# A change to a kernel

A Trainium2 kernel in Tile. Each change is traced through the code before it is run; then its result is given, and at the end why.

## The inputs

From the reference program:

~~~python
kernel_name = 'mk_gnn_ffn_d1_gnn_r8_933d51'
~~~

The reference program's inputs, by name, type and shape:

~~~text
x: float32 [1250, 512]
src: int32 [20000]
dst: int32 [20000]
L0_gnn_W_self: float32 [512, 512]
L0_gnn_W_neigh: float32 [512, 512]
L0_gnn_b: float32 [512]
L0_ffn_w_gate: float32 [1408, 512]
L0_ffn_w_up: float32 [1408, 512]
L0_ffn_w_down: float32 [512, 1408]
~~~

## The kernel

This version passes the check below.

~~~python
from contextlib import ExitStack
import concourse.bass as bass
import concourse.tile as tile
from concourse import mybir
from concourse._compat import with_exitstack
from concourse.masks import make_identity
F32 = mybir.dt.float32
F32R = mybir.dt.float32r
FP16 = mybir.dt.float16
BF16 = mybir.dt.bfloat16
I32 = mybir.dt.int32
AF = mybir.ActivationFunctionType
ALU = mybir.AluOpType
AX = mybir.AxisListType
PSUM = bass.MemoryType.PSUM
P = 128
N = 1250
E = 20000
D = 512
F = 1408
KC = D // P
FC = F // P
NT = (N + P - 1) // P
ROWS = [min(P, N - j * P) for j in range(NT)]
NG = NT // 2
RUN = [17] * (NT - 1) + [13]
EC = (E + P - 1) // P
EPAD = E + P * max(RUN)
NONE = 4096
XS = 1024.0
GBUF = 8
OC = 6
PRIO = 1500
WIN_AT = 3
PVS = [9] * FC
PAS = [0, 1, 2, 3, 4, 5, 6, 7, 8, 9, 9]
PVB = [3, 6, 9]
PVP = [4, 5, 6, 7, 8, 9, 9, 9, 9, 9, 9]
PAP = [4, 5, 6, 7, 8, 9, 9, 9, 9, 9, 9]
SINGLE = True
SHIFT = 1
A0, A1, B0, B1 = 0.0, 0.45, 0.5, 0.95
SHS, SHP, SHA = 1.0, 1.0, 1.0
BLOCKS = ((0, 4), (4, 8), (8, 11))
def merged(*streams):
    steps = []
    for n, (s, a, b) in enumerate(streams):
        total, at = sum(c for c, _ in s) or 1.0, 0.0
        for i, (c, f) in enumerate(s):
            steps.append((a + (b - a) * at / total, n, i, c, f))
            at += c
    return [(c, f) for _, _, _, c, f in sorted(steps, key=lambda t: t[:3])]
@with_exitstack
def gnn_ffn(ctx, tc, x, edges, dst_t, w_self, w_neigh, b, w_gate, w_up, w_down, out):
    nc = tc.nc
    V, S, T, G = nc.vector, nc.scalar, nc.tensor, nc.gpsimd
    one = ctx.enter_context(tc.tile_pool(name="one", bufs=1))
    dram = ctx.enter_context(tc.tile_pool(name="dram", bufs=1, space=bass.MemoryType.DRAM))
    w16 = ctx.enter_context(tc.tile_pool(name="w16", bufs=3))
    h4 = ctx.enter_context(tc.tile_pool(name="h4", bufs=8))
    t2 = ctx.enter_context(tc.tile_pool(name="t2", bufs=4))
    q1 = ctx.enter_context(tc.tile_pool(name="q1", bufs=2))
    gp = ctx.enter_context(tc.tile_pool(name="gp", bufs=GBUF))
    ohp = ctx.enter_context(tc.tile_pool(name="ohp", bufs=4))
    x1p = ctx.enter_context(tc.tile_pool(name="x1p", bufs=4))
    xtp = ctx.enter_context(tc.tile_pool(name="xtp", bufs=2))
    f1 = ctx.enter_context(tc.tile_pool(name="f1", bufs=4))
    sm = ctx.enter_context(tc.tile_pool(name="sm", bufs=4))
    ps = ctx.enter_context(tc.tile_pool(name="ps", bufs=8, space=PSUM))
    def t2k(tag="t2k"):
        return t2.tile([P, D], F32, name=tag, tag=tag, bufs=4)
    def raw2():
        return t2.tile([P, 2, D], F32, name="raw", tag="raw", bufs=3)
    def bank(shape, dt=F32, tag="mm"):
        bufs = {"mm": 2, "gate": 3, "agg": 2, "sm": 1}[tag]
        return ps.tile(shape, dt, name="bank_" + tag, tag=tag, bufs=bufs)
    LN_ES = (V, V, V, V, V)
    LNS = ((0,), (1,), (2, 3), (4, 5, 6), (7, 8, 9))
    SUMS = [S] * 8 + [V] * 3
    CW = 4
    CMPS = [V] * FC
    TS = [G] * 3 + [V] * 8
    SCALES = [S, V] * 6
    D_SUM = V
    warm = one.tile([P, 1], F32, name="warm")
    V.memset(warm, 0.0)
    S.activation(warm, warm, AF.Silu)
    dst_i = f1.tile([P, EC], I32, name="dst_i", tag="a")
    identf = one.tile([P, P], F32, name="identf")
    make_identity(nc, identf)
    ident16 = one.tile([P, P], FP16, name="ident16")
    V.tensor_copy(ident16, identf)
    iota_i = f1.tile([P, P], I32, name="iota_i", tag="a")
    G.iota(iota_i, pattern=[[1, P]], base=0, channel_multiplier=0)
    iota16 = one.tile([P, P, OC], FP16, name="iota16")
    V.tensor_copy(iota16, iota_i[:, :, None].to_broadcast([P, P, OC]))
    run_i = one.tile([P, 2], I32, name="run_i")
    G.iota(run_i[:, 0:1], pattern=[[0, 1]], base=0, channel_multiplier=RUN[0])
    G.iota(run_i[:, 1:2], pattern=[[0, 1]], base=0, channel_multiplier=RUN[-1])
    run_f = one.tile([P, 2], F32, name="run_f")
    V.tensor_copy(run_f, run_i)
    ones_f = one.tile([P, P], F32, name="ones_f")
    V.memset(ones_f, 1.0)
    ones16 = one.tile([P, 1], FP16, name="ones16")
    V.memset(ones16, 1.0)
    bias_b = one.tile([P, D], F32, name="bias_b")
    def rsqrt(v, n, e=V, scale=1.0):
        bufs = 4 if n <= 2 else 2
        r = sm.tile([P, n], F32, name="rs_r", tag=f"rs_r{n}", bufs=bufs)
        t = sm.tile([P, n], F32, name="rs_t", tag=f"rs_t{n}", bufs=bufs)
        u = sm.tile([P, n], F32, name="rs_u", tag=f"rs_u{n}", bufs=bufs)
        def square_v(o, q):
            if n == 1 and e is V:
                V.scalar_tensor_tensor(o, q, v, q, ALU.mult, ALU.mult)
            else:
                e.tensor_tensor(o, q, q, ALU.mult)
                e.tensor_tensor(o, o, v, ALU.mult)
        def shifted(o, q, c, m):
            if e is V:
                V.scalar_tensor_tensor(o, q, c, m, ALU.add, ALU.mult)
            else:
                w = q if o is m else o
                e.tensor_scalar(w, q, c, None, ALU.add)
                e.tensor_tensor(o, w, m, ALU.mult)
        V.tensor_scalar(r.bitcast(I32), v.bitcast(I32), -0.5, float(0x5F3759DF), ALU.mult, ALU.add)
        square_v(t, r)
        shifted(u, t, -10.0 / 3, t)
        shifted(r, u, 5.0, r)
        square_v(t, r)
        e.tensor_scalar(u, t, -0.5 * 0.375 ** 3 * scale, 1.5 * 0.375 * scale, ALU.mult, ALU.add)
        e.tensor_tensor(r, r, u, ALU.mult)
        return r
    def stats(mv, xt):
        st = sm.tile([P, 6], F32, name="bn_st", tag="bn_st")
        V.bn_stats(st, xt)
        V.bn_aggr(mv, st)
    def split_r(dst_hi, dst_lo, src, lo_engine=None):
        S.activation(dst_hi, src, AF.Copy)
        (lo_engine or V).tensor_tensor(dst_lo, src, dst_hi.bitcast(F32), ALU.subtract)
    def load_x(j, tag):
        r = ROWS[j]
        pool = {"x1": x1p, "g": gp, "rl": t2}[tag]
        xt = pool.tile([P, D], F32, name=tag, tag=tag)
        if r < P:
            G.memset(xt, 0.0)
        nc.sync.dma_start(xt[:r], x[j * P:j * P + r, :])
        return xt
    deg = one.tile([P, NT], F32, name="deg")
    ed, dl = [], []
    def windows():
        dst_f = f1.tile([P, EC], F32, name="dst_f", tag="a")
        V.tensor_copy(dst_f, dst_i)
        below = one.tile([P, NT], F32, name="below")
        V.memset(below[:, 0:1], 0.0)
        junk = f1.tile([P, EC], F32, name="junk", tag="a")
        for j in range(1, NT):
            V.tensor_scalar(junk, dst_f, float(j * P), None, ALU.is_lt, ALU.add, accum_out=below[:, j:j + 1])
        start_ps = bank([P, NT])
        T.matmul(start_ps, ones_f, below, start=True, stop=True)
        start_i = one.tile([P, NT], I32, name="start_i")
        V.tensor_scalar(start_i[:, 0:NT - 1], start_ps[:, 0:NT - 1], run_f[:, 0:1], None, ALU.add)
        V.tensor_scalar(start_i[:, NT - 1:NT], start_ps[:, NT - 1:NT], run_f[:, 1:2], None, ALU.add)
        for j in range(NT):
            e = one.tile([P, RUN[j], 2], I32, name=f"ed{j}")
            G.indirect_dma_start(
                out=e.rearrange("p r c -> p (r c)"), out_offset=None, in_=edges,
                in_offset=bass.IndirectOffsetOnAxis(ap=start_i[:, j:j + 1], axis=0))
            ed.append(e)
    def local_dst(j):
        d_ = one.tile([P, RUN[j]], FP16, name=f"dl{j}")
        V.tensor_scalar(d_, ed[j][:, :, 1], float(-j * P), None, ALU.add)
        dl.append(d_)
    def load_gnn(w):
        raws = []
        for k in range(0, KC, 2):
            raw = raw2()
            nc.sync.dma_start(raw, w[k * P:(k + 2) * P, :].rearrange("(k p) d -> p k d", p=P))
            raws.append(raw)
        return raws
    wns = w16.tile([P, 2, KC, 2, D], FP16, name="wns", tag="w16")
    wsc = one.tile([P, 2], F32, name="wsc")
    wun = one.tile([P, 2], F32, name="wun")
    def split_gnn(i, raws, ex):
        ssq = sm.tile([P, 2], F32, name="ssq", tag="ssq")
        for h, raw in enumerate(raws):
            S.activation(wns[:, i, 2 * h:2 * h + 2, 0, :].bitcast(BF16), raw, AF.Square, accum_out=ssq[:, h:h + 1])
        f2 = bank([P, 1])
        for h in range(2):
            T.matmul(f2, ones_f, ssq[:, h:h + 1], start=(h == 0), stop=(h == 1))
        c, ic = wsc[:, i:i + 1], wun[:, i:i + 1]
        V.tensor_scalar(c.bitcast(I32), f2.bitcast(I32), -0.5, float(0x5F3759DF + (13 << 23)), ALU.mult, ALU.add)
        V.tensor_scalar(c.bitcast(I32), c.bitcast(I32), 0x7F800000, None, ALU.bitwise_and)
        last = V.tensor_scalar(ic.bitcast(I32), c.bitcast(I32), -1.0, float((254 + ex) << 23), ALU.mult, ALU.add)
        for h, raw in enumerate(raws):
            hi, lo = (wns[:, i, 2 * h:2 * h + 2, q, :] for q in range(2))
            S.activation(hi, raw, AF.Copy, scale=c)
            V.scalar_tensor_tensor(lo, raw, c, hi, ALU.mult, ALU.subtract)
        return [wns[:, i, k] for k in range(KC)], last.ins
    table = dram.tile([NT * P, 2 * D], FP16, name="table")
    base_d = dram.tile([NT * P, D], F32, name="base_d")
    def mm3(acc, xh, xl, wts, ks, last):
        for k in ks:
            T.matmul(acc, xh(k), wts[k][:, 0, :], start=(k == 0), stop=False)
        for k in ks:
            T.matmul(acc, xl(k), wts[k][:, 0, :], start=False, stop=False)
        for k in ks:
            T.matmul(acc, xh(k), wts[k][:, 1, :], start=False, stop=(k == last))
    def transpose4(src, tag):
        tp = bank([P, KC, P], tag=tag)
        for k in range(KC):
            T.transpose(tp[:, k, :], src[:, k * P:(k + 1) * P], identf)
        return tp
    xnt = {}
    def ln1(js, xts, e=V):
        n = len(js)
        mv = sm.tile([P, n, 2], F32, name="l_mv", tag=f"l_mv{n}", bufs=2)
        v = sm.tile([P, n], F32, name="l_v", tag=f"l_v{n}", bufs=2)
        for i in range(n):
            with tc.issue_after(scaled) if js[0] > 1 else ExitStack():
                stats(mv[:, i, :], xts[i])
        V.tensor_scalar(v, mv[:, :, 1], 1e-5, None, ALU.add)
        rs = rsqrt(v, n, e, XS)
        for i, j in enumerate(js):
            xn = t2k()
            V.tensor_scalar(xn, xts[i], mv[:, i, 0:1], rs[:, i:i + 1], ALU.subtract, ALU.mult)
            yield j, xn
    def xn_t(j, xn):
        tp = transpose4(xn, "agg")
        if j % 2 == 0:
            pair = h4.tile([P, 2, 2, KC, P], FP16, name="xh", tag="h4")
            xnt[j], xnt[j + 1] = pair[:, 0], pair[:, 1]
        xh = xnt[j]
        S.activation(xh[:, 0], tp, AF.Copy)
        V.tensor_tensor(xh[:, 1], tp, xh[:, 0], ALU.subtract)
    def product(j, wts):
        xh = xnt[j]
        y = bank([P, D], tag="gate")
        mm3(y, lambda k: xh[:, 0, k, :], lambda k: xh[:, 1, k, :], wts, range(KC), KC - 1)
        return y
    def neigh_part(j, wts):
        y = product(j, wts)
        yt = t2.tile([P, 2 * D], FP16, name="yt", tag="rl")
        a = S.activation(yt[:, 0:D], y, AF.Copy, scale=2.0 ** -12)
        v = V.scalar_tensor_tensor(yt[:, D:2 * D], y, 2.0 ** -12, yt[:, 0:D], ALU.mult, ALU.subtract)
        nc.sync.dma_start(table[j * P:(j + 1) * P, :], yt)
        return a.ins, v.ins
    kept = {}
    def self_part(j, wts):
        acc = product(j, wts)
        bt = t2k("rl" if j < 2 else "t2k")
        V.scalar_tensor_tensor(bt, acc, wun[:, 1:2], bias_b, ALU.mult, ALU.add)
        nc.sync.dma_start(base_d[j * P:(j + 1) * P, :], bt)
        kept[j] = bt
    wgt = one.tile([P, KC, F], FP16, name="wgt")
    wut = one.tile([P, 6, F], FP16, name="wut")
    s_all = one.tile([P, FC, 4, 2], F32, name="s_all")
    th_all = one.tile([P, FC, 8], F32, name="th_all")
    sg = one.tile([P, FC, KC], F32, name="sg")
    su = one.tile([P, FC, 2], F32, name="su")
    rf = one.tile([P, FC, 6], FP16, name="rf")
    rs_all = one.tile([P, FC, 6], F32, name="rs_all")
    wdt = []
    raws = {}
    junk16 = one.tile([P, P], BF16, name="junk16")
    def group_sums(raw, n, s, engine):
        if engine is S:
            for g in range(n):
                S.activation(junk16, raw[:, g], AF.Abs, accum_out=s[:, g:g + 1])
        else:
            V.tensor_reduce(s, raw, AX.X, ALU.add, apply_absolute_value=True)
    def grouped(raw):
        return raw.rearrange("p w (g i) -> p (w g) i", i=P)
    def sums(f, engine):
        group_sums(grouped(raws[f]), 2 * KC, s_all[:, f].rearrange("p a b -> p (a b)"), engine)
    def scales(f0, f1_):
        n = f1_ - f0
        s, th = s_all[:, f0:f1_], th_all[:, f0:f1_]
        sf = s.rearrange("p f a b -> p (f a b)")
        V.tensor_scalar(sf, sf, 1.0 / P, 1e-5, ALU.mult, ALU.add)
        V.tensor_scalar(th.rearrange("p f k -> p (f k)"), sf, 0.5, None, ALU.mult)
        ra = sm.tile([P, FC, 2], F32, name="q_ra", tag="q_ra", bufs=2)[:, 0:n]
        V.reciprocal(ra, s[:, :, 2:4, 0])
        V.tensor_scalar(sg[:, f0:f1_].rearrange("p f (a b) -> p f a b", b=2), s[:, :, 0:2], 1.0 / XS, None, ALU.mult)
        r = sm.tile([P, FC, 2], F32, name="q_r", tag="q_r", bufs=2)[:, 0:n]
        e = sm.tile([P, FC, 2], F32, name="q_e", tag="q_e", bufs=2)[:, 0:n]
        V.tensor_tensor(r, s[:, :, 2:4, 1], ra, ALU.mult)
        V.tensor_scalar(e, r, 1.0, None, ALU.max)
        V.tensor_scalar(e.bitcast(I32), e.bitcast(I32), 0x7F800000, None, ALU.bitwise_and)
        V.scalar_tensor_tensor(su[:, f0:f1_], e, 1.0 / (XS * XS), s[:, :, 2:4, 0], ALU.mult, ALU.mult)
        c = rs_all[:, f0:f1_, 0:4:2]
        q = rs_all[:, f0:f1_, 1:4:2]
        V.tensor_scalar(c.bitcast(I32), e.bitcast(I32), -1.0, float(264 << 23), ALU.mult, ALU.add)
        V.tensor_tensor(r, r, c, ALU.mult)
        V.tensor_copy(rf[:, f0:f1_, 0:4:2], c)
        V.tensor_copy(rf[:, f0:f1_, 1:4:2], r)
        V.tensor_copy(q, rf[:, f0:f1_, 1:4:2])
        V.tensor_tensor(rs_all[:, f0:f1_, 4:6], r, q, ALU.subtract)
        V.tensor_copy(rf[:, f0:f1_, 4:6], rs_all[:, f0:f1_, 4:6])
    def codes(raw, n, th, cmp_engine=V, t_engine=V):
        t = q1.tile([P, 2 * KC, P], FP16, name="q_t", tag="q_t")[:, 0:n]
        c = q1.tile([P, 2 * KC, P], FP16, name="q_c", tag="q_c")[:, 0:n]
        S.activation(t, raw, AF.Sign)
        S.activation(raw, raw, AF.Abs)
        for h in ((0, n),) if CW >= n else ((0, CW), (CW, n)):
            q = slice(*h)
            cmp_engine.tensor_tensor(c[:, q], raw[:, q], th[:, q].to_broadcast([P, h[1] - h[0], P]), ALU.is_gt)
        t_engine.tensor_tensor(t, t, c, ALU.mult)
        return t
    def prep_gate_up(f, cmp_engine=V, t_engine=V, scale_engine=V):
        fs = slice(f * P, (f + 1) * P)
        t = codes(grouped(raws.pop(f)), 2 * KC, th_all[:, f, :, None], cmp_engine, t_engine)
        nc.sync.dma_start(wgt[:, :, fs], t[:, 0:KC], transpose=True)
        w = q1.tile([P, 6, P], FP16, name="q_w", tag="q_w")
        if scale_engine is S:
            for i in range(6):
                S.activation(w[:, i], t[:, KC + (i if i < 4 else 2 * i - 7)], AF.Copy, scale=rs_all[:, f, i:i + 1])
        else:
            V.tensor_tensor(w[:, 0:4], t[:, KC:], rf[:, f, 0:4, None].to_broadcast([P, 4, P]), ALU.mult)
            V.tensor_tensor(w[:, 4:6], t[:, KC + 1::2], rf[:, f, 4:6, None].to_broadcast([P, 2, P]), ALU.mult)
        nc.sync.dma_start(wut[:, :, fs], w, transpose=True)
    DC = [(0, 4), (4, 4), (8, 3)]
    def prep_down(c, o2):
        f0, n = DC[c]
        rt = raw2()
        raw = rt.rearrange("p o d -> p (o d)")[:, 0:2 * n * P]
        nc.sync.dma_start(raw.rearrange("p (o d) -> p o d", o=2),
                          w_down[2 * o2 * P:(2 * o2 + 2) * P, f0 * P:(f0 + n) * P].rearrange("(o p) d -> p o d", p=P))
        raw = raw.rearrange("p (g i) -> p g i", i=P)
        s = sm.tile([P, 2 * KC], F32, name="q_s", tag="q_s")[:, 0:2 * n]
        th = sm.tile([P, 2 * KC], F32, name="q_th", tag="q_th")[:, 0:2 * n]
        group_sums(raw, 2 * n, s, D_SUM)
        V.tensor_scalar(s, s, 1.0 / P, 1e-5, ALU.mult, ALU.add)
        V.tensor_scalar(th, s, 0.5, None, ALU.mult)
        t = codes(raw, 2 * n, th[:, :, None])
        for g in range(2 * n):
            S.activation(raw[:, g], t[:, g], AF.Copy, scale=s[:, g:g + 1])
        if o2 == 0:
            wt = w16.tile([P, KC, 2, D], F32R, name="wt", tag="w16")
            wdt.extend(wt[:, k] for k in range(n))
            wds.append(wt)
        for i in range(2):
            o = 2 * o2 + i
            tp = bank([P, n, P])
            for g in range(n):
                T.transpose(tp[:, g, :], raw[:, i * n + g, :], identf)
            os_ = slice(o * P, (o + 1) * P)
            split_r(wds[c][:, 0:n, 0, os_], wds[c][:, 0:n, 1, os_], tp)
    wds = []
    def onehot(dcols, n):
        oh = ohp.tile([P, P, OC], FP16, name="oh", tag="oh")
        V.tensor_tensor(oh[:, :, 0:n], iota16[:, :, 0:n], dcols[:, None, :].to_broadcast([P, P, n]), ALU.is_equal)
        return oh
    def gather(idx):
        g = gp.tile([P, 2 * D], FP16, name="g", tag="g")
        G.indirect_dma_start(out=g, out_offset=None, in_=table[:, :],
                             in_offset=bass.IndirectOffsetOnAxis(ap=idx, axis=0))
        return g
    chunks = [(j, c) for j in range(NT) for c in range(RUN[j])]
    gs, ohs = {}, {}
    accs = {}
    def need_gather(n):
        while len(gs) <= min(n, len(chunks) - 1):
            j, c = chunks[len(gs)]
            gs[(j, c)] = gather(ed[j][:, c, 0:1])
    def need_onehot(n):
        while len(ohs) <= min(n, len(chunks) - 1):
            j, c = chunks[len(ohs)]
            m = min(OC, RUN[j] - c)
            if c == 0:
                local_dst(j)
            oh = onehot(dl[j][:, c:c + m], m)
            for i in range(m):
                ohs[(j, c + i)] = oh[:, :, i]
    def agg_chunk(n):
        j, c = chunks[n]
        if c == 0:
            accs[j] = (bank([P, D], tag="agg"), bank([P, 1], tag="sm"))
        acc, dg = accs[j]
        need_gather(n + GBUF - 2)
        need_onehot(n)
        g, oh = gs[(j, c)], ohs[(j, c)]
        last = c == RUN[j] - 1
        T.matmul(acc, oh, g[:, 0:D], start=(c == 0), stop=False)
        T.matmul(acc, oh, g[:, D:2 * D], start=False, stop=last)
        T.matmul(dg, oh, ones16, start=(c == 0), stop=last)
        if last:
            V.tensor_copy(deg[:, j:j + 1], dg)
    def node_loads(j):
        bt = t2k("rl")
        nc.sync.dma_start(bt, base_d[j * P:(j + 1) * P, :])
        return bt, load_x(j, "rl")
    def node_h(j, acc, degree, bt, ss):
        rd = sm.tile([P, 1], F32, name="rd", tag="rd")
        V.tensor_scalar(rd, degree, 1.0, None, ALU.max)
        V.reciprocal(rd, rd)
        V.tensor_scalar(rd, rd, wun[:, 0:1], None, ALU.mult)
        h = t2k()
        V.scalar_tensor_tensor(h, acc, rd, bt, ALU.mult, ALU.add)
        V.scalar_tensor_tensor(h, h, 0.01, h, ALU.mult, ALU.max)
        V.scalar_tensor_tensor(bt, h, 1.0, h, ALU.mult, ALU.mult, accum_out=ss)
        return h
    def node_a(hs, xrs, ss):
        n = len(hs)
        V.tensor_scalar(ss, ss, 1e-24, None, ALU.max)
        rn = rsqrt(ss, n)
        mv = sm.tile([P, n, 2], F32, name="n_mv", tag=f"n_mv{n}")
        x1s, xns = [], []
        for i in range(n):
            x1 = x1p.tile([P, D], F32, name="x1", tag="x1")
            V.scalar_tensor_tensor(x1, hs[i], rn[:, i:i + 1], xrs[i], ALU.mult, ALU.add)
            stats(mv[:, i, :], x1)
            x1s.append(x1)
        v = sm.tile([P, n], F32, name="n_v", tag=f"n_v{n}")
        V.tensor_scalar(v, mv[:, :, 1], 1e-5, None, ALU.add)
        rs = rsqrt(v, n, V, XS)
        for i in range(n):
            xn = t2k()
            V.tensor_scalar(xn, x1s[i], mv[:, i, 0:1], rs[:, i:i + 1], ALU.subtract, ALU.mult)
            xns.append(xn)
        return x1s, xns
    def node_b(xn, xt_g, half, dma):
        sl = slice(half * P, (half + 1) * P)
        if dma:
            xl = q1.tile([P, 2, D], FP16, name="xl", tag="xl")
            S.activation(xl[:, 0], xn, AF.Copy)
            V.tensor_tensor(xl[:, 1], xn, xl[:, 0], ALU.subtract)
            nc.sync.dma_start(xt_g.rearrange("p i k n -> p (i k) n")[:, :, sl], xl.rearrange("p i d -> p (i d)"),
                              transpose=True)
        else:
            tp = transpose4(xn, "agg")
            S.activation(xt_g[:, 0, :, sl], tp, AF.Copy)
            V.tensor_tensor(xt_g[:, 1, :, sl], tp, xt_g[:, 0, :, sl], ALU.subtract)
    def ffn_steps(g, xt_g, x1s):
        n = P + ROWS[2 * g + 1]
        hs, pend = [], []
        def finish():
            f, pu, sl = pend.pop()
            u = f1.tile([P, 2 * P], F32, name="u", tag="u", bufs=2)[:, 0:n]
            S.activation(u, pu[:, 0], AF.Copy, scale=su[:, f, 0:1])
            V.scalar_tensor_tensor(u, pu[:, 1], su[:, f, 1:2], u, ALU.mult, ALU.add)
            hh = sl
            V.tensor_tensor(hh, u, sl, ALU.mult)
            if f % 2 == 0:
                hs.append(h4.tile([P, 2, 2, 2 * P], F32R, name="hp", tag="h4"))
            hp = hs[-1]
            S.activation(hp[:, 0, f % 2, 0:n], hh, AF.Copy)
            return hp[:, 1, f % 2, 0:n], hh, hp[:, 0, f % 2, 0:n].bitcast(F32)
        def chunk(f):
            fs = slice(f * P, (f + 1) * P)
            pg = [bank([P, 2, 2 * P], tag="gate") for _ in range(2)]
            for k in range(KC):
                o = pg[k // 2][:, k % 2, 0:n]
                T.matmul(o, wgt[:, k, fs], xt_g[:, 0, k, 0:n], start=True, stop=False)
                T.matmul(o, wgt[:, k, fs], xt_g[:, 1, k, 0:n], start=False, stop=True)
            a = f1.tile([P, 2 * P], F32, name="a", tag="a")[:, 0:n]
            S.activation(a, pg[0][:, 0, 0:n], AF.Copy, scale=sg[:, f, 0:1])
            lo = finish() if pend else None
            for k in range(1, KC):
                V.scalar_tensor_tensor(a, pg[k // 2][:, k % 2, 0:n], sg[:, f, k:k + 1], a, ALU.mult, ALU.add)
            if lo:
                V.tensor_tensor(*lo, ALU.subtract)
            sl = a
            S.activation(sl, a, AF.Silu)
            pu = bank([P, 2, 2 * P], tag="mm")[:, :, 0:n]
            for h in range(2):
                o, ka, kb = pu[:, h], 2 * h, 2 * h + 1
                T.matmul(o, wut[:, ka, fs], xt_g[:, 0, ka, 0:n], start=True, stop=False)
                T.matmul(o, wut[:, ka, fs], xt_g[:, 1, ka, 0:n], start=False, stop=False)
                T.matmul(o, wut[:, kb, fs], xt_g[:, 0, kb, 0:n], start=False, stop=False)
                T.matmul(o, wut[:, kb, fs], xt_g[:, 1, kb, 0:n], start=False, stop=False)
                T.matmul(o, wut[:, 4 + h, fs], xt_g[:, 0, kb, 0:n], start=False, stop=True)
            pend.append((f, pu, sl))
            if f == FC - 1:
                V.tensor_tensor(*finish(), ALU.subtract)
        dacc = {}
        def down(i, ks):
            j = 2 * g + i
            r = ROWS[j]
            if ks[0] == 0:
                dacc[i] = bank([P, D], tag="mm")[0:r]
            ts = slice(i * P, i * P + r)
            mm3(dacc[i], lambda k: hs[k // 2][:, 0, k % 2, ts], lambda k: hs[k // 2][:, 1, k % 2, ts], wdt, ks, FC - 1)
            if ks[-1] == FC - 1:
                ot = t2k()
                V.tensor_tensor(ot[0:r], dacc[i], x1s[i][0:r], ALU.add)
                nc.sync.dma_start(out[j * P:j * P + r, :], ot[0:r])
        steps = [(2.14, lambda f=f: chunk(f)) for f in range(FC)]
        for i in range(2):
            for ks in ((0, 1, 2), (3, 4, 5), (6, 7, 8), (9, 10)):
                steps.append((0.64 * len(ks), lambda i=i, ks=ks: down(i, ks)))
        return steps
    def run(steps):
        for _, f in steps:
            f()
    xin = [load_x(0, "x1")]
    wn_raw = load_gnn(w_neigh)
    xin += [load_x(j, "x1") for j in range(1, 4)]
    xin += [load_x(j, "g") for j in range(4, NT)]
    nc.sync.dma_start(dst_i, dst_t)
    early = [w16.tile([P, 4, 2, D], F32, name="early", tag="w16") for _ in range(2)]
    ws_raw = []
    def load_early(q):
        fs = slice(q * 4 * P, (q + 1) * 4 * P)
        for i, w in enumerate((w_gate, w_up)):
            nc.sync.dma_start(early[q][:, :, i, :], w[fs, :].rearrange("(f p) d -> p f d", p=P))
        for f in range(4):
            raws[4 * q + f] = early[q][:, f]
    load_early(0)
    with tc.high_priority():
        ready = [r for js, e in zip(LNS[:1], LN_ES) for r in ln1(js, [xin[j] for j in js], e)]
    wn, scaled = split_gnn(0, wn_raw, 2)
    lns = (r for js, e in zip(LNS[1:], LN_ES[1:]) for r in ln1(js, [xin[j] for j in js], e))
    xn_t(*ready[0])
    ready += [next(lns) for _ in range(2)]
    ydone = []
    for j in range(NT):
        if j + 1 < NT:
            xn_t(*ready[j + 1])
        ydone.append(neigh_part(j, wn))
        if j + 3 < NT:
            ready.append(next(lns))
        if j == WIN_AT:
            with tc.issue_after(ydone[-2][1]):
                windows()
        if j == 1:
            ws_raw.extend(load_gnn(w_self))
            nc.sync.dma_start(bias_b, b.to_broadcast([P, D]))
        if j == 2:
            load_early(1)
    ws, _ = split_gnn(1, ws_raw, -10)
    def sums_of(f):
        if f >= 8:
            raw = raw2()
            fs = slice(f * P, (f + 1) * P)
            nc.sync.dma_start(raw[:, 0, :], w_gate[fs, :])
            nc.sync.dma_start(raw[:, 1, :], w_up[fs, :])
            raws[f] = raw
        sums(f, SUMS[f])
    def paced(fn, *a, pv, pa):
        with ExitStack() as st:
            if pa < NT:
                st.enter_context(tc.issue_after(ydone[pa][0]))
            if pv < NT:
                st.enter_context(tc.issue_after(ydone[pv][1]))
            fn(*a)
    prep = []
    for i, (a_, b_) in enumerate(BLOCKS):
        prep += [(0.5, lambda f=f: paced(sums_of, f, pv=PVS[f], pa=PAS[f])) for f in range(a_, b_)]
        prep.append((0.5, lambda a_=a_, b_=b_, i=i: paced(scales, a_, b_, pv=PVB[i], pa=NT)))
        prep += [(1.0, lambda f=f: paced(prep_gate_up, f, CMPS[f], TS[f], SCALES[f], pv=PVP[f], pa=PAP[f])) for f in range(a_, b_)]
    downs = [(0.5, lambda c=c, o=o: prep_down(c, o)) for c in range(3) for o in range(KC // 2)]
    selfs = [(2.6, lambda j=j: self_part(j, ws)) for j in range(NT)]
    xts, x1s, loads, hv, ss = {}, {}, {}, {}, {}
    def node_1(j):
        g, i = divmod(j, 2)
        if i == 0:
            ss[g] = sm.tile([P, 2], F32, name="ss", tag="ss")
        with tc.high_priority(PRIO):
            node_chain(j, g, i)
    def node_chain(j, g, i):
        hv[j] = node_h(j, accs[j][0], deg[:, j:j + 1], loads[j][0], ss[g][:, i:i + 1])
        if SINGLE or g == 0:
            q, xns = node_a([hv[j]], [loads[j][1]], ss[g][:, i:i + 1])
            x1s[g] = x1s.get(g, []) + q
            if i == 0:
                xts[g] = xtp.tile([P, 2, KC, 2 * P], FP16, name="xt_g", tag="xt_g")
            node_b(xns[0], xts[g], i, True)
        elif i:
            x1s[g], xns = node_a([hv[j - 1], hv[j]], [loads[j - 1][1], loads[j][1]], ss[g])
            xts[g] = xtp.tile([P, 2, KC, 2 * P], FP16, name="xt_g", tag="xt_g")
            for q in range(2):
                node_b(xns[q], xts[g], q, True)
    def agg_steps(j):
        steps = []
        if j >= NT:
            return steps
        n0 = chunks.index((j, 0))
        for c in range(RUN[j]):
            def f(j=j, c=c, n=n0 + c):
                if c == 4:
                    loads[j] = (kept[j], xin[j]) if j < 2 else node_loads(j)
                agg_chunk(n)
            steps.append((0.45, f))
        steps.append((0.0, lambda j=j: node_1(j)))
        return steps
    first = agg_steps(0) + agg_steps(1) + (agg_steps(2) if SHIFT else [])
    run(merged((selfs, 0.0, SHS), (prep, 0.0, SHP), (first, 0.0, SHA)))
    for g in range(NG):
        steps = ffn_steps(g, xts[g], x1s[g])
        if g == 0:
            steps = merged((steps[:FC], 0.0, 1.0), (downs, 0.0, 1.0)) + steps[FC:]
        ja = 2 * g + 2 + SHIFT
        run(merged((steps, 0.0, 1.0), (agg_steps(ja), A0, A1), (agg_steps(ja + 1), B0, B1)))
    tot = one.tile([P, 1], F32, name="tot")
    V.tensor_reduce(tot, deg, AX.X, ALU.add)
    tot_ps = bank([1, 1], tag="sm")
    T.matmul(tot_ps, tot, ones_f[:, 0:1], start=True, stop=True)
    bad = one.tile([1, 1], I32, name="bad")
    V.tensor_scalar(bad, tot_ps, float(E), None, ALU.not_equal)
    rv = nc.values_load(bad[0:1, 0:1], min_val=0, max_val=1)
    with tc.If(rv):
        for g in range(NG):
            xt_g = xtp.tile([P, 2, KC, 2 * P], FP16, name="xt_g", tag="xt_g")
            for i in range(2):
                j = 2 * g + i
                acc = t2k()
                dg = one.tile([P, 1], F32, name="slow_deg")
                V.memset(acc, 0.0)
                V.memset(dg, 0.0)
                with tc.For_i(0, EC, 1) as c:
                    e = sm.tile([P, 2], I32, name="slow_e", tag="slow_e")
                    nc.sync.dma_start(e, edges[bass.ds(c * P, P), :])
                    d_ = sm.tile([P, 1], FP16, name="slow_d", tag="slow_d")
                    V.tensor_scalar(d_, e[:, 1:2], float(-j * P), None, ALU.add)
                    gt = gather(e[:, 0:1])
                    oh = onehot(d_, 1)[:, :, 0]
                    pa = bank([P, D], tag="agg")
                    T.matmul(pa, oh, gt[:, 0:D], start=True, stop=False)
                    T.matmul(pa, oh, gt[:, D:2 * D], start=False, stop=True)
                    pd = bank([P, 1], tag="sm")
                    T.matmul(pd, oh, ones16, start=True, stop=True)
                    V.tensor_tensor(acc, pa, acc, ALU.add)
                    V.tensor_tensor(dg, pd, dg, ALU.add)
                if i == 0:
                    ssg = sm.tile([P, 2], F32, name="ss", tag="ss")
                bt, xr = node_loads(j)
                hv[i] = (node_h(j, acc, dg, bt, ssg[:, i:i + 1]), xr)
            xs, xns = node_a([hv[0][0], hv[1][0]], [hv[0][1], hv[1][1]], ssg)
            for i in range(2):
                node_b(xns[i], xt_g, i, False)
            run(ffn_steps(g, xt_g, xs))
_ORDER = ["x", "edges", "dst_t", "L0_gnn_W_self", "L0_gnn_W_neigh", "L0_gnn_b",
          "L0_ffn_w_gate", "L0_ffn_w_up", "L0_ffn_w_down"]
def layout(inputs):
    import numpy as np
    a = {k: np.ascontiguousarray(v) for k, v in inputs.items()}
    src, dst = a.pop("src"), a.pop("dst")
    edges = np.empty((EPAD, 2), np.int32)
    edges[:E, 0] = src
    edges[:E, 1] = dst
    edges[E:, 0] = 0
    edges[E:, 1] = NONE
    a["edges"] = edges
    dst_t = np.full((P * EC,), NONE, np.int32)
    dst_t[:E] = dst
    a["dst_t"] = dst_t.reshape(P, EC)
    a["L0_gnn_b"] = a["L0_gnn_b"].reshape(1, D)
    return {k: a[k] for k in _ORDER}
def kernel(**inputs):
    import concourse.bacc as bacc
    from concourse.bass_utils import run_bass_kernel_spmd
    arrays = {f"in_{k}_dram": v for k, v in layout(inputs).items()}
    nc = bacc.Bacc("TRN2", target_bir_lowering=False, num_devices=1)
    args = [nc.dram_tensor(k, v.shape, mybir.dt.from_np(v.dtype), kind="ExternalInput").ap()
            for k, v in arrays.items()]
    args.append(nc.dram_tensor("out_0_dram", (N, D), F32, kind="ExternalOutput").ap())
    with tile.TileContext(nc, schedule_with_timeline_sim=True) as tc:
        gnn_ffn(tc, *args)
    r = run_bass_kernel_spmd(nc, [arrays], core_ids=[0])
    return r.results[0]["out_0_dram"]
TLS = True
~~~

## The check

Each version is built for the chip and then run in the instruction-level simulator with its race detector on. The run must end, and the outputs must be finite and agree with the reference within bounds. A version can fail by a data race, a semaphore race, a deadlock, NaN or inf, wrong values, a read of memory that it has not written, or a refusal by the build. The simulator fills memory that was never written with NaN and refuses most reads of bytes that still belong to an earlier tile. Tile gives a tile its slot at its first write; tiles of one tag take their slots in the order in which the code first writes them, while other ready work may be reordered; a deadlock over slots is found when the kernel is built. The race detector takes semaphore waits and drains, with what follows from them, as order. Queue order serves between TensorE's matmuls and transposes, except in the row-tile case below; on another engine it does not order a compute instruction's write after an earlier compute instruction's read, whatever the distance. It also counts as data races, when nothing orders them, two engines on one PSUM bank and 32-partition quadrant, reads included; two matmuls from different row tiles of one tiling mode into one bank and quadrant; and two Pool instructions in which different Q7 cores both read or both write the same 16 partitions, the cores being counted from each operand's start partition. A wait on an engine's compute instruction covers its earlier compute instructions. Most reads of SBUF or PSUM bytes last written under another tensor's name are refused, padding included.

## Change 1, to the kernel above

~~~diff
--- before.py
+++ after.py
@@ -32,6 +32,8 @@
 OC = 6
 PRIO = 1500
 WIN_AT = 3
+TOK0 = 9
+ORDER = ("s0 p0 p1 p2 p3 s1 p4 p5", "n0 p6 p7 s2 p8", "n1 p9 p10")
 PVS = [9] * FC
 PAS = [0, 1, 2, 3, 4, 5, 6, 7, 8, 9, 9]
 PVB = [3, 6, 9]
@@ -543,11 +545,22 @@
             if pv < NT:
                 st.enter_context(tc.issue_after(ydone[pv][1]))
             fn(*a)
-    prep = []
-    for i, (a_, b_) in enumerate(BLOCKS):
-        prep += [(0.5, lambda f=f: paced(sums_of, f, pv=PVS[f], pa=PAS[f])) for f in range(a_, b_)]
-        prep.append((0.5, lambda a_=a_, b_=b_, i=i: paced(scales, a_, b_, pv=PVB[i], pa=NT)))
-        prep += [(1.0, lambda f=f: paced(prep_gate_up, f, CMPS[f], TS[f], SCALES[f], pv=PVP[f], pa=PAP[f])) for f in range(a_, b_)]
+    token = []
+    def last_on(engine):
+        return next(i for i in reversed(nc.cur_bb.bb.instructions) if i.engine == engine)
+    dve = ydone[0][1].engine
+    def in_turn(fn, *a):
+        with tc.issue_after(token[-1]) if token else ExitStack():
+            fn(*a)
+        token.append(last_on(dve))
+    def step(what):
+        kind, i = what[0], int(what[1:])
+        if kind == "s":
+            return 0.5, lambda: in_turn(scales, *BLOCKS[i])
+        if kind == "p":
+            return 1.0, lambda: in_turn(prep_gate_up, i, CMPS[i], TS[i], SCALES[i])
+        return 0.0, lambda: in_turn(node_1, i)
+    sum_steps = [(0.5, lambda f=f: paced(sums_of, f, pv=PVS[f], pa=PAS[f])) for f in range(FC)]
     downs = [(0.5, lambda c=c, o=o: prep_down(c, o)) for c in range(3) for o in range(KC // 2)]
     selfs = [(2.6, lambda j=j: self_part(j, ws)) for j in range(NT)]
     xts, x1s, loads, hv, ss = {}, {}, {}, {}, {}
@@ -581,10 +594,16 @@
                     loads[j] = (kept[j], xin[j]) if j < 2 else node_loads(j)
                 agg_chunk(n)
             steps.append((0.45, f))
-        steps.append((0.0, lambda j=j: node_1(j)))
+        if j > 1:
+            steps.append((0.0, lambda j=j: node_1(j)))
         return steps
-    first = agg_steps(0) + agg_steps(1) + (agg_steps(2) if SHIFT else [])
-    run(merged((selfs, 0.0, SHS), (prep, 0.0, SHP), (first, 0.0, SHA)))
+    token.append(ydone[TOK0][1])
+    turns, at = [], 0.0
+    for part in ORDER:
+        turns.append(([step(w) for w in part.split()], at, at + 1 / 3 - 0.01))
+        at += 1 / 3
+    run(merged((sum_steps, 0.0, 0.2), (selfs, 0.0, SHS), (agg_steps(0), 0.0, 0.32), (agg_steps(1), 0.33, 0.65),
+               (agg_steps(2), 0.67, 1.0), *turns))
     for g in range(NG):
         steps = ffn_steps(g, xts[g], x1s[g])
         if g == 0:
~~~

### Trace

1. The diff, hunk by hunk.
- Hunk 1 adds `TOK0 = 9` and `ORDER`, which lists scales steps s0..s2, prep steps p0..p10 and node steps n0, n1.
- Hunk 2 replaces `prep` with `token`, `last_on`, `dve`, `in_turn`, `step` and `sum_steps`. It touches `raws`, tags "raw", "q_t", "q_c", "q_w", tiles `s_all`, `th_all`, `rf`, `rs_all`, and adds NoSync edges through `issue_after`.
- Hunk 3 removes `node_1` from `agg_steps` for j = 0, 1, seeds `token` with `ydone[9][1]`, and rebuilds the `merged` call. It changes the trace order of tags "raw", "agg", "sm", "gate", "rl", "t2k", "x1".

2. Positions in `merged`, from `a + (b - a) * at / total`.
- `sum_steps`: total 5.5, so step f sits at 0.2·f/11: f=0 at 0, f=3 at 0.0545, f=7 at 0.127, f=8 at 0.145, f=9 at 0.164, f=10 at 0.182.
- Turn 1 spans 0 to 0.3233 with total 0.5+4+0.5+2 = 7: s0 at 0, p0 at 0.0231, p1 at 0.0693, p2 at 0.115, p3 at 0.162, s1 at 0.208, p4 at 0.231, p5 at 0.277.
- Turn 2 starts at 0.3333 with total 3.5: n0 and p6 at 0.3333, p7 at 0.426, s2 at 0.518, p8 at 0.564.
- Turn 3 starts at 0.6667: n1 and p9 at 0.6667, p10 at 0.828.
- `selfs` j sits at j/10. `agg_steps(0)` has 17 chunks, total 7.65; the last sits at 0.32·16/17 = 0.301.

3. Ties at position 0 sort by stream number n: `sum_steps` is 0, `selfs` 1, `agg_steps(0)` 2, turn 1 is 5. The trace order begins `sums_of(0)`, `self_part(0)`, `agg_chunk(0)`, then s0 = `scales(0, 4)`. Next come `sums_of(1)` at 0.0182, `agg_chunk(1)` at 0.0188, p0 at 0.0231, `sums_of(2)` at 0.0364, `agg_chunk(2)` at 0.0376 and `sums_of(3)` at 0.0545.

4. Who writes `s_all[:, 0:4]` before s0 reads it? `scales` opens with `s, th = s_all[:, f0:f1_], th_all[:, f0:f1_]` and `V.tensor_scalar(sf, sf, 1.0 / P, 1e-5, ALU.mult, ALU.add)`, so it reads f = 0..3, which is 32 fp32 columns per partition. The only writer is `group_sums`, called on `s_all[:, f]`. With `SUMS[0]` = S, `S.activation(junk16, raw[:, g], AF.Abs, accum_out=s[:, g:g + 1])` fills columns 0..7 for f = 0. Columns 8..31 belong to f = 1, 2, 3, whose sums are traced after s0. `s_all` is allocated by `one.tile` and no memset of it is printed. In the passing version `prep` lists all `sums_of` of a block before that block's `scales` in one stream; the change splits them into two streams and loses this order.

5. Could the schedule still run sums 1..3 first? Dependencies follow trace order: s0 reads and writes `sf`, and the later `accum_out` writes to columns 8..31 become write-after-read and write-after-write dependents of s0. They are forced to run after it. The edge to `token[-1]` = `ydone[9][1]` only delays s0, and it delays those sums with it. On every schedule s0 reads 24 columns that nothing has written.

6. What does that read meet? `s_all` is in pool `one` with `bufs=1`, under its own name, first written by `sums_of(0)`. Its bytes 32..127 per partition are either never written, and so filled with NaN, or left by an earlier tile, in which case the read is refused. Either way it is a read of unwritten memory. If the value were carried on, NaN would enter `th_all[:, 1:4]`, `sg`, `su`, `rf` and `rs_all` for f = 1..3. `sg[:, f, 0:1]` scales the gate in `chunk(f)`, so it would reach `hs`, `dacc` and `out`. The read itself comes first.

7. Other scales steps. s1 at 0.208 reads f = 4..7, last summed at 0.127. s2 at 0.518 reads f = 8..10, last summed at 0.182. Both have their writers traced earlier. `raws.pop(f)` in pf follows `sums(f)` for every f: p0 0.023 > 0, p1 0.069 > 0.018, p3 0.162 > 0.055, p8 0.564 > 0.145. This matters because `codes` overwrites `raw` with `AF.Abs`, and each `raws[f]` key exists when it is used.

8. Does tag "raw" (`bufs=3`) deadlock, which the build would find earlier than step 4's read? Allocation order: two tiles for `wn_raw`, two for `ws_raw`, then f = 8, 9, 10, then the `prep_down` tiles. `wn_raw` and `ws_raw` are released by `split_gnn`, traced before the merge. Tiles 8, 9, 10 then hold exactly three slots until p8, p9, p10. `prep_down` is traced in the g = 0 loop, after p10, and nothing in the token chain waits on it. The three loads are traced early on the sync queue but wait for slots only on `split_gnn(0, ...)` and `split_gnn(1, ...)`, which need no later DMA. No cycle forms.

9. Node steps moved out of `agg_steps`. n0 at 0.3333 needs `accs[0]`, `loads[0]` and `deg[:, 0:1]`. `loads[0]` is set at c = 4, position 0.075, from `kept[0]`; `deg` is copied at 0.301. `agg_steps(1)` starts at 0.33 and takes the second "agg" slot, before n0 is traced; `bufs` is 2. Its `kept[1]` lookup at 0.33+0.075 follows `self_part(1)` at 0.1. The last chunk of j = 1 is at 0.631, before n1 at 0.6667. `agg_steps(2)` starts at 0.67 and needs the slot of `accs[0]`, freed by n0. The "sm" bank (`bufs` 1) is freed by `V.tensor_copy(deg[:, j:j + 1], dg)` at each last chunk. `node_1(2)` sits at 1.0, as the closing step.

10. Token chain on VectorE: s0, p0..p3, s1, p4, p5, n0, p6, p7, s2, p8, n1, p9, p10, each issued after the previous step's last VectorE instruction. Every edge points to an instruction traced earlier, so the edges alone form no cycle. For p0..p2 `TS` is G and VectorE still does the compare, so each step places an instruction there. With slots: "w16" holds `wns` and both `early` tiles, and `wt` waits for p3, p7 and the `selfs`, all traced before `downs`. "rl" (4 slots) holds `kept[0]`, `kept[1]` and the two tiles of `node_loads(2)` at 0.748, by which time n0 and n1 have been traced. "x1" gives node 0's `x1` a slot of `xin[2]` or `xin[3]`, released by `ln1`.

11. `last_on` reads `nc.cur_bb.bb.instructions` and `.engine`. The lines that define these attributes are not printed, so whether they raise at build time is left open.

12. Weighing. No new operand, engine or tile size appears, and the slot checks in steps 8 to 10 close. The fault of steps 4 to 6 holds on every schedule: `scales(0, 4)` is traced after only `sums_of(0)` and reads `s_all[:, 1:4]`, never written. The later writes are ordered behind it, so no data race is expected there. The forecast is a failure on this read of unwritten SBUF. The second possibility is that it is reported as NaN further along, and a build error from step 11 is a smaller one.

Verdict before the run: it reads memory that it has not written, or goes out of bounds (chance of passing: 3 in 100).

### Result

The version read memory that it had not written, or went out of bounds.

~~~text
RuntimeError: Attempt to read data for sbuf tensor s_all_126 (id: 23) accessed memory that's partially uninitialized
~~~

## Trying a fix

Steps 3 to 5 found this fault: the named `s_all_126` is `s_all`, partly unwritten when s0 reads 32 columns. The repair must trace sums 1 to 3 before s0; a zero-width span for `sum_steps` ties every sum at 0.0, where stream number 0 sorts first.

~~~diff
--- before.py
+++ after.py
@@ -603,5 +603,5 @@
         turns.append(([step(w) for w in part.split()], at, at + 1 / 3 - 0.01))
         at += 1 / 3
-    run(merged((sum_steps, 0.0, 0.2), (selfs, 0.0, SHS), (agg_steps(0), 0.0, 0.32), (agg_steps(1), 0.33, 0.65),
+    run(merged((sum_steps, 0.0, 0.0), (selfs, 0.0, SHS), (agg_steps(0), 0.0, 0.32), (agg_steps(1), 0.33, 0.65),
                (agg_steps(2), 0.67, 1.0), *turns))
     for g in range(NG):
~~~

All eleven sums are traced before s0, so each `scales` step reads only written columns, and the turns keep their order. The three "raw" tiles for f = 8, 9, 10 are requested earlier, but still after `split_gnn(0, ...)` and `split_gnn(1, ...)`, which free their slots, and their count stays three. The failing version was built without a slot deadlock. What remains is a second fault in the moved node steps, hidden by the stopped run; that weighs little. Chance of passing: 88 in 100.

The patched version passed the check.

The run confirms that the read is gone and that the build still finds no slot deadlock; the patched version was not run on a chip. The patch cures the fault. It moves more than s0 needs, which is `sums_of(1)` to `sums_of(3)`: sums 4 to 10 also lose their spread over 0 to 0.2. Starting the first turn after 0.0545 would be another place to mend.

## Why change 1 failed

The deciding rule comes from the code: `merged` sorts by position, then stream number, and dependencies follow the resulting trace order. The original lines were protected because `prep` listed a block's `sums_of` ahead of its `scales` in one stream.

By the code, a chip would be harmed too (not run): `th_all`, `sg`, `su`, `rf` and `rs_all` for f = 1..3 would be computed from leftover bytes, and `scales(0, 4)` runs once.

The trace in hindsight. The forecast before the first run was right, and for the right cause; steps 3 to 5 decided it.

One reason given in step 7 is false: the overwrite of `raw` with `AF.Abs` in `codes` would not change the sums, because `group_sums` adds absolute values. The order matters there because, for f = 0 to 7, `raws.pop(f)` removes the key that `sums` looks up, and for f = 8 to 10 `sums_of` sets the key that `raws.pop(f)` needs.

The first result settles step 11, which rested on left-out lines: `last_on` raised nothing, since the version was built and ran. It also confirms that the build found no slot deadlock (steps 8 to 10), and it settles the doubt of step 12: the read itself was refused, before any NaN was reported. The trace named no second fault, and the pass of the patched version shows none, with the node steps and the token chain left as the change wrote them.

To carry over. When a change splits one ordered step list into several streams for `merged`, compute each step's position and tie-break, and check that every column a consumer such as `scales` reads has its writer traced earlier.
